# A change to a kernel

A Trainium2 kernel in raw Bass. Each change is traced through the code before it is run; then its result is given, and at the end why.

## The inputs

From the reference program:

~~~python
kernel_name = 'mk_xattn_ffn_d1_seqx_r8_6e47cb'
~~~

The reference program's inputs, by name, type and shape:

~~~text
x: float32 [4, 256, 128]
ctx_1024: float32 [4, 512, 128]
L0_xattn_cos: float32 [512, 32]
L0_xattn_sin: float32 [512, 32]
L0_xattn_ln_lat_g: float32 [128]
L0_xattn_ln_lat_b: float32 [128]
L0_xattn_ln_ctx_g: float32 [128]
L0_xattn_ln_ctx_b: float32 [128]
L0_xattn_Wq: float32 [128, 1024]
L0_xattn_Wkv: float32 [128, 2048]
L0_xattn_Wo: float32 [1024, 128]
L0_xattn_bo: float32 [128]
L0_ffn_gamma1: float32 [128]
L0_ffn_Wq: float32 [128, 128]
L0_ffn_bq: float32 [128]
L0_ffn_Wdown: float32 [128, 64]
L0_ffn_bdown: float32 [64]
L0_ffn_Wup: float32 [64, 256]
L0_ffn_bup: float32 [256]
L0_ffn_Wo: float32 [128, 128]
L0_ffn_bo: float32 [128]
L0_ffn_gamma2: float32 [128]
L0_ffn_Wg: float32 [128, 8]
L0_ffn_bg: float32 [8]
L0_ffn_We: float32 [8, 128, 128]
~~~

## The kernel

This version passes the check below. Parts that the changes do not touch are left out, as marked.

~~~python
import concourse.bass as bass
from concourse import mybir
from contextlib import ExitStack
fp32 = mybir.dt.float32
fp32r = mybir.dt.float32r
ALU = mybir.AluOpType
ACT = mybir.ActivationFunctionType
AX = mybir.AxisListType.X
NB = 4
NT = 256
NS = 512
D = 128
H = 16
DH = 64
HALF = DH // 2
INNER = H * DH
PAIRS = H // 2
NPAIR = NB * PAIRS
TT = NT // 128
SC = NS // 128
# ... lines 21 to 40 left out
LAST = NB - 1
# ... lines 42 to 72 left out
    "gate_exps": [(13, None)],
    "gates": [(14, "first")],
    "add_bias": [(1, 1)],
    "two_norms": [(2, 1)],
    "xl_bias": [(4, -1)],
    "products_1a": [(4, 1)],
    "products_1b": [(5, 1)],
    "weigh_1a": [(7, 0), (7, 1)],
    "weigh_1b": [(7, 1), (8, -1)],
    "mean_square": [(11, 1)],
    "sum_experts_0": [(16, 0)],
    "sum_experts_1a": [(16, 1)],
    "sum_experts_1b": [(17, 0)],
# ... lines 86 to 93 stand in the diff
        return (slot, place) == (NPAIR - 2, 1)
    last = NPAIR if step.startswith("weigh_1") else NPAIR - 1
    if b >= LAST - 1 and slot > last:
        return False
    return b < LAST and places[-1 if b == LAST - 1 else 0] == (slot - PAIRS * (b + 1), place)
def side_step(slot, pos):
    for b in range(NB):
        at = slot - PAIRS * (b + 1), pos
        name = POST_STEPS.get(at) if b < LAST else None
        if b == LAST - 2:
            name = LATE_STEPS.get(at, name)
        if name and (b < LAST - 1 or slot < NPAIR):
            return name, b
        name = PREP_STEPS.get((slot - PAIRS * (b - 1), pos)) if b else None
# ... lines 108 to 114 stand in the diff
    for slot in range(-KEYS_AHEAD, AFTER + 1):
        for at, pos in ((slot - 1, "c"), (slot, "a"), (slot, "b")):
            if side_step(at, pos) and at < AFTER:
                steps.append(side_step(at, pos))
    banks = {(name, b): k for name, b, k in TAIL_STEPS}
    steps += banks
    banks.update(FIRST_BANKS)
    order, used = {}, [0] * SIDE_BANKS
    for step in steps:
        k = banks.get(step, 0)
        order[step] = (k, used[k])
        used[k] += 1
    return order
SIDE = side_order()
def value_units(slot):
# ... lines 130 to 132 left out
    if p >= PAIRS - 2 and b + 1 < NB:
        first = 8 * (b + 1) + 2 * (p - (PAIRS - 2))
        return [first, first + 1]
    if 1 <= p <= 4 and 0 <= b < NB:
# ... lines 137 to 146 left out
def projections():
    units = []
    for slot in range(-KEYS_AHEAD, AFTER):
        if slot + KEYS_AHEAD < NPAIR:
            units.append(("keys", slot + KEYS_AHEAD))
        if 0 <= slot + 1 < NPAIR:
            units.append(("queries", slot + 1))
# ... lines 154 to 159 left out
def xattn_ffn(nc, x, ctx, cos, sin, ln_lat_g, ln_lat_b, ln_ctx_g, ln_ctx_b, Wq, Wkv, Wo, bo,
              gamma1, f_Wq, f_bq, f_Wdown, f_bdown, f_Wup, f_bup, f_Wo, f_bo, gamma2, f_Wg, f_bg, f_We, out):
    es = ExitStack()
    with es:
        def sb(name, shape, dt=fp32):
            return es.enter_context(nc.sbuf_tensor(name, shape, dt))
        def pb(name):
            return es.enter_context(nc.psum_tensor(name, [128, 512], fp32))
        def sem(name):
            return es.enter_context(nc.semaphore(name))
        x_in = sb("x_in", [128, NB * TT, D])
        ctx_in = sb("ctx_in", [128, 2, SC, D])
        cos_in = sb("cos_in", [128, SC, HALF])
        sin_in = sb("sin_in", [128, SC, HALF])
# ... lines 174 to 180 stand in the diff
        CTX_G, CTX_B, LAT_G, LAT_B, GAM1, GAM2 = (vec[:, i:i + 1] for i in range(6))
        bdown_c = sb("bdown_c", [L, 1])
        bo_r = sb("bo_r", [128, D])
        fbo_r = sb("fbo_r", [128, D])
        fbq_r = sb("fbq_r", [128, D])
# ... lines 186 to 191 stand in the diff
        wqS = sb("wqS", [128, 2, INNER], fp32r)
        wvS = sb("wvS", [128, 2, INNER], fp32r)
        wo = sb("wo", [128, PAIRS, D])
        fwq = sb("fwq", [128, D])
        fwdown = sb("fwdown", [128, L])
        fwup = sb("fwup", [L, 2 * D])
        fwkv = sb("fwkv", [L, 4 * D])
        fbkv = sb("fbkv", [128, 4 * D])
        fwo = sb("fwo", [128, D])
        fwg = sb("fwg", [128, NE])
        fwe = sb("fwe", [128, NE, D])
        fwg_less = sb("fwg_less", [128, NE])
        fbg_less = sb("fbg_less", [128, NE])
        c_stat = sb("c_stat", [128, SC, 6])
        c_mv = sb("c_mv", [128, SC, 2])
        c_rstd = sb("c_rstd", [128, SC])
        ctx_n = sb("ctx_n", [128, SC, D])
# ... lines 209 to 222 left out
        v = sb("v", [128, SC, INNER])
        e = sb("e", [128, 3, 2, SC, NT])
        u = sb("u", [128, PAIRS, NT])
        spread_f = u[:, :, 0:128]
        on = sb("on", [128, PAIRS, NT])
# ... lines 228 to 255 left out
        half_p = sb("half_p", [128, SC])
        sc = es.enter_context(nc.psum_tensor("sc", [128, 2, 512], fp32))
        sc_bank = [sc[:, h, :] for h in range(2)]
        own_bank = pb("own_bank")
        pj_k = [pb(f"pj_k{i}") for i in range(2)]
        pv_bank = pb("pv")
        sum_bank = pb("sums")
        q2_bank = own_bank[:, 0:D]
        att_bank = own_bank[:, NT:2 * NT].rearrange("p (h g) -> p h g", h=G)
        rec = sum_bank[:, NT:2 * NT]
        o2_bank = own_bank[:, D:2 * D]
        first_value_banks = [pv_bank, sum_bank] * 2
        side_banks = [pb("side")] + sc_bank + [own_bank] + pj_k + [pv_bank, sum_bank]
        ld = {n: sem(f"ld_{n}") for n in ("wk", "trig", "x", "wv", "wq", "bias", "wo", "ffn")}
# ... lines 270 to 276 stand in the diff
        s_wk = sem("s_wk")
        s_wq = sem("s_wq")
        s_wv = sem("s_wv")
        s_spread = sem("s_spread")
        s_kv_columns = sem("s_kv_columns")
        s_cstat = sem("s_cstat")
        s_crstd = sem("s_crstd")
        s_ctxn = sem("s_ctxn")
        s_lstat = sem("s_lstat")
        s_lrstd = sem("s_lrstd")
        s_latn = sem("s_latn")
        s_ctxT = sem("s_ctxT")
        s_latT = sem("s_latT")
# ... lines 290 to 356 left out
        own_pool = sem("own_pool")
# ... lines 358 to 372 left out
        def query_bank(j):
            return pj_k[PLACE["queries", j] % 2]
# ... lines 375 to 382 left out
        @block.sync
        def _(sp):
            x_v = x.rearrange("b (t p) d -> p (b t) d", p=128)
            ctx_v = ctx.rearrange("b (c p) d -> p (b c) d", p=128)
            out_v = out.rearrange("b (t p) d -> b p t d", p=128)
            def load_ctx(b):
                if b >= 2:
                    sp.wait_ge(s_ctxn, b - 1)
                sp.dma_start(ctx_in[:, b % 2, :, :], ctx_v[:, SC * b:SC * b + SC, :]).then_inc(ld_ctx[b], 16)
            def load_vec(columns):
                for i in columns:
                    col = (ln_ctx_g, ln_ctx_b, ln_lat_g, ln_lat_b, gamma1, gamma2)[i]
                    sp.dma_start(vec[:, i:i + 1], col.rearrange("(p a) -> p a", a=1)).then_inc(ld_vec[i], 16)
# ... lines 396 to 406 stand in the diff
                    sp.wait_ge(s_krot, j - 1)
                for r in range(4):
                    to, at = HALF * r, HALF * (r ^ 1)
                    if j or r < 2:
                        sp.dma_start(kswap[to:to + HALF, j % 2, :], ksin[at:at + HALF, j % 2, :])\
                            .then_inc(s_kswap[j % 2], 16)
            later = []
            for dst, src, name in (
                     (wo[:, :, :], Wo.rearrange("(g p) n -> p g n", p=128), "wo"), (fwq[:, :], f_Wq, "ffn"),
                     (fwdown[:, :], f_Wdown, "ffn"), (fwup[:, :], f_Wup, "ffn"), (fwo[:, :], f_Wo, "ffn"),
                     (fwg[:, :], f_Wg, "ffn"), (fwe[:, :, :], f_We.rearrange("e d f -> d e f"), "ffn"),
                     (bdown_c[:, :], f_bdown.rearrange("(p a) -> p a", a=1), "bias")):
                later.append((dst, src, name))
            for dst, row in ((bo_r, bo), (fbo_r, f_bo), (fbq_r, f_bq), (fbup_r, f_bup), (fbg_r, f_bg)):
                later.append((dst[:, :], row.rearrange("(a n) -> a n", a=1).to_broadcast([128, row.shape[0]]), "bias"))
            for j in range(NPAIR):
# ... lines 423 to 425 left out
                for dst, src, name in later[3 * j - 3:3 * j] if j else ():
                    sp.dma_start(dst, src).then_inc(ld[name], 16)
            for b in range(LAST):
                if b == LAST - 1:
                    sp.wait_ge(t_y[0], 1)
                    sp.dma_start(out_v[LAST, :, 0, :], x_in[:, TT * LAST, :]).then_inc(s_out, 16)
                sp.wait_ge(s_y, TT * (b + 1))
                sp.dma_start(out_v[b], x_in[:, TT * b:TT * b + TT, :]).then_inc(s_out, 16)
            sp.wait_ge(s_out, 16 * (LAST + TT))
        @block.tensor
        def _(pe):
# ... lines 437 to 440 left out
            def bank_free(kind, n):
# ... lines 442 to 446 left out
                elif kind == "queries":
# ... lines 448 to 460 left out
            def queries(j):
# ... lines 462 to 466 left out
                bank_free("queries", j)
                cols = slice(128 * p, 128 * p + 128)
                split3(query_bank(j)[:, 0:NT], wqS[:, 0, cols], wqS[:, 1, cols], latT[:, 0, :], latT[:, 1, :]).then_inc(s_qproj, 1)
            def values(n):
                b, unit = divmod(n, 8)
                half, c = divmod(unit, SC)
# ... lines 473 to 478 left out
                rows = slice(128 * c, 128 * c + 128)
                cols = slice(512 * half, 512 * half + 512)
                split3(value_bank(n)[:, :], ctxT[:, b % 2, 0, rows], ctxT[:, b % 2, 1, rows], wvS[:, 0, cols], wvS[:, 1, cols])\
                    .then_inc(s_vproj, 1)
            def scores(j, half):
# ... lines 484 to 488 left out
                for c in range(2):
                    chunk = slice(128 * (2 * half + c), 128 * (2 * half + c) + 128)
                    for k_part, q_part in ((0, 0), (0, 1), (1, 0)):
                        for h in range(2):
                            rows = slice(DH * h, DH * h + DH)
                            last = nc.tensor.matmul(sc[:, h, c * NT:(c + 1) * NT], ks[rows, j % 3, k_part, chunk],
                                                    qs[rows, j % 2, q_part, :], start=(k_part + q_part == 0),
                                                    stop=(k_part == 1))
                last.then_inc(s_score, 1)
            def times_values(j):
# ... lines 499 to 505 left out
                for c in range(SC):
                    for h in range(2):
                        col = 128 * p + DH * h
                        last = nc.tensor.matmul(outputs_bank(j)[DH * h:DH * h + DH, 0:NT], v[:, c, col:col + DH],
                                                e[:, j % 3, h, c, :], start=(c == 0), stop=(c == SC - 1))
                last.then_inc(s_pv, 1)
            def sums(j):
# ... lines 513 to 520 left out
                n = SC
# ... lines 522 to 532 left out
            def transposes(side, tiles):
                for t, tile in enumerate(tiles):
                    last = nc.tensor.transpose(side[:, 128 * t:128 * t + 128], tile, ident[:, :])
                return last
            def bank_ready(name, b, k, n):
                if n:
                    pe.wait_ge(s_side_free[k], n)
                if (name, b) in FIRST_STEPS:
# ... lines 541 to 547 left out
                elif k == 7:
                    pe.wait_ge(s_recS, NB)
                elif k >= 4:
                    pe.wait_ge(s_qlo, NPAIR)
                    pe.wait_ge(s_kmul, 2 * NPAIR)
                    pe.wait_ge(s_v, 8 * NB)
            def bias_first(name):
                k, n = SIDE[name, LAST]
                bank_ready(name, LAST, k, n)
                nc.tensor.matmul(side_banks[k][:, 0:D], ident[:, :], fbq_r[:, :], start=True, stop=False)
            def side_product(name, b):
# ... lines 559 to 561 left out
                tiles = [int(tile)] if tile else range(TT)
                source = {"query_down": "h_T", "query": "h_T", "down": "h_T", "out_proj2": "o_T",
                          "gate": "h2_T", "keyval2": "down" if tile else None}.get(name)
                adds = name == "out_proj2" and b >= LAST - 1
                if source and not adds:
                    pe.wait_ge(*taken(f"{source}/{tile}" if tile else source, b))
                def columns(t):
                    return slice(0, D) if tile else slice(t * D, (t + 1) * D)
                def residual_first(width, addend):
                    nc.tensor.matmul(side[:, 0:width], ident[:, :], addend, start=True, stop=False)
                    pe.wait_ge(*taken(f"{source}/{tile}" if tile else source, b))
                bank_ready(name, b, k, n)
                if name == "ctx_T":
# ... lines 575 to 584 stand in the diff
                elif name.startswith("norm"):
                    if name == "norm0":
                        pe.wait_ge(s_recS, b + 1)
                    if name == "norm0" and b == 0:
                        pe.wait_ge(s_spread, 1)
                    for i in range(2):
                        p = 2 * int(name[4]) + i
                        dst = side[:, i * NT:(i + 1) * NT]
                        last = nc.tensor.matmul(dst, spread[:, p, :], recS[:, 1, :], start=True, stop=True)
                elif name == "out_proj":
                    if b == 0:
                        pe.wait_ge(ld["wo"], 16)
                    if tile == "0":
                        pe.wait_ge(s_xb, b + 1)
                    for t in tiles:
                        if tile:
                            nc.tensor.matmul(side[:, 0:D], ident[:, :], x_in[:, TT * b + t, :], start=True, stop=False)
# ... lines 602 to 612 left out
                elif name == "query_down":
                    if b == 0:
                        pe.wait_ge(ld["ffn"], 16 * 6)
# ... lines 616 to 636 left out
                elif name in ("logits", "outputs"):
                    n, width = (GD, NT) if name == "logits" else (G, D)
                    for i in range(n):
                        if i % (n // 2) == 0:
                            pe.wait_ge(t_prod if name == "logits" else t_prod2, 2 * i // n + 1)
                        last = nc.tensor.matmul(side[:, 0:width], ident[:, :], prod[:, 0, width * i:width * i + width],
# ... lines 643 to 667 left out
                elif name == "gate":
                    for t in tiles:
                        at = 0 if tile else t * NE
                        if b >= LAST - 1:
                            nc.tensor.matmul(side[:, at:at + NE], ident[:, :], fbg_less[:, :], start=True, stop=False)
# ... lines 673 to 685 left out
            def keep_busy(count, bank):
                for _ in range(count):
                    nc.tensor.matmul(bank[:, 0:128], ident[:, :], ident[:, :], start=True, stop=True)
            for name, b in FIRST_STEPS[:3]:
                keep_busy(WARM_UP[name], pv_bank)
                side_product(name, b)
            for slot in range(-KEYS_AHEAD, NPAIR - 2):
                if slot + KEYS_AHEAD < NPAIR:
                    if slot != 0:
                        keys(slot + KEYS_AHEAD)
                    if slot == 1 - KEYS_AHEAD:
                        keep_busy(WARM_UP["lat_T"], pv_bank)
                        side_product("lat_T", 0)
                    if slot == -1:
                        keep_busy(WARM_UP["queries"], pv_bank)
                elif slot + 1 < NPAIR:
                    queries(slot + 1)
                side_at(slot - 1, "c")
                if queries_ahead(slot):
                    queries(slot + 1)
                if slot == 0:
                    keep_busy(WARM_UP["scores"], pv_bank)
                if 0 <= slot < NPAIR:
                    scores(slot, 0)
# ... lines 710 to 713 left out
                if 0 <= slot + 1 < NPAIR and slot + KEYS_AHEAD < NPAIR and not queries_ahead(slot):
                    queries(slot + 1)
# ... lines 716 to 726 left out
                if 0 <= slot < NPAIR:
                    scores(slot, 1)
# ... lines 729 to 732 left out
            scores(j, 0)
            queries(j + 1)
            sums(j - 1)
            scores(j, 1)
            side_at(j, "a")
            scores(j + 1, 0)
            side_at(j + 1, "a")
            scores(j + 1, 1)
            times_values(j - 1)
            side_product("moe3", LAST - 2)
            sums(j + 1)
            times_values(j)
            times_values(j + 1)
            for name, b, k in TAIL_STEPS[1:]:
                if b == LAST and name in BIASES_AT:
                    bias_first(BIASES_AT[name])
                side_product(name, b)
        @block.scalar
        def _(act):
            def own(ins):
                own.n += 1
# ... lines 754 to 761 stand in the diff
                if j >= 3:
                    act.wait_ge(s_score, 2 * (j - 3) + 2)
                nc.scalar.activation(ks[:, j % 3, 0, :], krot[:, j % 2, :], ACT.Copy).then_inc(s_khi, 1)
            def query_hi(j):
                act.wait_ge(s_qproj, j + 1)
                if j >= 2:
                    act.wait_ge(s_score, 2 * (j - 2) + 2)
                nc.scalar.activation(qs[:, j % 2, 0, :], query_bank(j)[:, 0:NT], ACT.Copy).then_inc(s_qhi, 1)
            def value_copy(n):
                b, unit = divmod(n, 8)
                half, c = divmod(unit, SC)
                act.wait_ge(s_vproj, n + 1)
                if b:
                    act.wait_ge(s_pv, PAIRS * (b - 1) + (PAIRS // 2 if half == 0 else PAIRS))
                nc.scalar.activation(v[:, c, 512 * half:512 * half + 512], value_bank(n)[:, :], ACT.Copy).then_inc(s_v, 1)
            def exps(j, half):
# ... lines 778 to 781 left out
                nc.scalar.activation(e[:, j % 3, :, 2 * half:2 * half + 2, :].rearrange("p h c n -> p h (c n)"),
                                     sc[:, :, :], ACT.Exp, scale=SCALE).then_inc(s_exp, 1)
            def attention_copy(j):
# ... lines 785 to 787 left out
                nc.scalar.activation(u[:, j % PAIRS, :], outputs_bank(j)[:, 0:NT], ACT.Copy).then_inc(s_u, 1)
            def side_taken(slot, pos):
                step = side_step(slot, pos)
                if step:
                    take(*step)
            def take(name, b):
                k = SIDE[name, b][0]
                side, free = side_banks[k], s_side_free[k]
                whole = name
                name, _, tile = name.partition("/")
                at = slice(0, D) if tile else slice(0, NT)
                to = slice(D * int(tile), D * int(tile) + D) if tile else slice(0, NT)
                if name == "ctx_T":
                    act.wait_ge(*made(name, b))
                    if b == 0:
                        act.wait_ge(ld_vec[0], 16)
                        act.wait_ge(ld_vec[1], 16)
                    else:
                        act.wait_ge(s_ctxT, b)
                    nc.scalar.activation(ctxT_f[:, :], side[:, :], ACT.Identity, scale=CTX_G, bias=CTX_B)\
# ... lines 808 to 815 stand in the diff
                        act.wait_ge(ld_vec[2], 16)
                        act.wait_ge(ld_vec[3], 16)
                    else:
                        act.wait_ge(s_latT, b)
                    nc.scalar.activation(latT_f[:, :], side[:, 0:NT], ACT.Identity, scale=LAT_G, bias=LAT_B)\
                        .then_inc(free, 1)
                elif name == "h_T":
                    if b == 0:
                        act.wait_ge(ld_vec[4], 16)
                    act.wait_ge(*made(whole, b))
                    nc.scalar.activation(hT[:, to], side[:, at], ACT.Copy, scale=GAM1).then_inc(free, 1)
                elif name == "down":
                    act.wait_ge(*made(whole, b))
                    nc.scalar.activation(dT[:, to], side[0:L, at], ACT.Identity, bias=bdown_c[:, :]).then_inc(free, 1)
                elif name == "query_down":
                    if b == 0:
                        act.wait_ge(ld["bias"], 16 * 6)
# ... lines 833 to 835 left out
                elif name == "o_T":
                    act.wait_ge(*made(whole, b))
                    nc.scalar.activation(oT[:, to], side[:, at], ACT.Copy).then_inc(free, 1)
                elif name == "h2_T":
# ... lines 840 to 842 left out
                    nc.scalar.activation(h2T[:, to], side[:, at], ACT.Copy, scale=GAM2).then_inc(free, 1)
                elif name.startswith("moe"):
                    t, half = divmod(int(name[3]), 2)
                    if name == "moe0":
                        if b:
                            scale_gates(b)
                        act.wait_ge(s_gate, TT * (b + 1))
                    if half == 0 and b:
                        act.wait_ge(s_y, TT * (b - 1) + t + 1)
                    act.wait_ge(*made(name, b))
                    for i in range(4):
                        last = nc.scalar.activation(moe[:, t, 4 * half + i, :], side[:, D * i:D * i + D], ACT.Copy,
                                                    scale=gate[:, t, 4 * half + i:4 * half + i + 1])
# ... lines 856 to 863 stand in the diff
            act.wait_ge(s_kmul, 1)
            for r in (2, 3):
                to, at = HALF * r, HALF * (r ^ 1)
                act.dma_start(kswap[to:to + HALF, 0, :], ksin[at:at + HALF, 0, :]).then_inc(s_kswap[0], 16)
            act.wait_ge(ld["wq"], 16)
            nc.scalar.activation(wqS[:, 0, :], wq_in, ACT.Copy).then_inc(s_wqhi, 1)
            take("lat_T", 0)
            def weight_exps(b, t):
                if b < LAST:
                    act.wait_ge(s_attm, TT * b + t + 1)
                elif t == 0:
                    act.wait_ge(*taken("logits", LAST))
                else:
                    act.wait_ge(s_attm, TT * LAST + 1)
                a = weights(b, t).rearrange("p h g -> p (h g)")
                nc.scalar.activation(a, a, ACT.Exp, scale=SCALE2).then_inc(s_atte, 1)
            def scale_gates(b):
# ... lines 881 to 883 left out
                for i in range(TT):
                    nc.scalar.activation(gate[:, i, :], gl[:, i, :], ACT.Copy, scale=gden[:, i:i + 1]).then_inc(s_gate, 1)
            def order_columns():
                act.wait_ge(ld["ffn"], 16 * 6)
                act.wait_ge(ld["bias"], 16 * 6)
                for src, dst in ((fwup, fwkv), (fbup_r, fbkv)):
                    of_heads = src[:, :].rearrange("p (g c) -> p g c", g=G)
                    for i in range(4):
                        part = of_heads[:, :, GD:2 * GD] if i % 2 else of_heads[:, :, 0:GD]
                        to = dst[:, D * i:D * i + D]
                        to = to.rearrange("p (c g) -> p g c", g=G) if i in (1, 2) else to.rearrange("p (g c) -> p g c", g=G)
                        nc.scalar.activation(to, part, ACT.Copy).then_inc(s_kv_columns, 1)
                for src, dst in ((fwg, fwg_less), (fbg_r, fbg_less)):
                    nc.scalar.activation(dst[:, :], src[:, :], ACT.Copy, scale=-1.0).then_inc(s_kv_columns, 1)
            def second_layer(slot, place):
                for b in range(NB):
# ... lines 900 to 906 left out
            def gate_exps(slot):
                for b in range(NB):
                    if stands("gate_exps", b, slot, None):
                        gate_exps_of(b)
            def first_residual(t):
                bank = side_banks[SIDE[f"out_proj/{t}", LAST][0]]
                act.wait_ge(t_stat, t + 1)
                nc.scalar.activation(x_in[:, TT * LAST + t, :], bank[:, 0:D], ACT.Copy).then_inc(t_row, 1)
            def from_bank(name, dst):
                k = SIDE[name, LAST][0]
                act.wait_ge(*made(name, LAST))
                nc.scalar.activation(dst, side_banks[k][:, 0:dst.shape[1]], ACT.Copy).then_inc(s_side_free[k], 1)
# ... lines 919 to 922 left out
            def copy_residual(name, b, dst):
                bank = side_banks[SIDE[name, b][0]]
                return nc.scalar.activation(dst, bank[:, 0:dst.shape[1]], ACT.Copy)
            def root_norm(t):
# ... lines 927 to 929 left out
                return nc.scalar.activation(hn2[:, t, :], xl[:, b % 2, t, :], ACT.Copy, scale=rr2[:, t:t + 1])
# ... lines 931 to 935 left out
            def root_norm_tile(t):
                k = SIDE[f"out_proj2/{t}", LAST][0]
                act.wait_ge(t_rr2, t + 1)
                nc.scalar.activation(hn2[:, t, :], side_banks[k][:, 0:D], ACT.Copy, scale=rr2[:, t:t + 1])\
                    .then_inc(s_side_free[k], 1)
            def gate_exps_from(name, b, t):
                at = 0 if "/" in name else NE * t
                return nc.scalar.activation(gl[:, t, :], side_banks[SIDE[name, b][0]][:, at:at + NE], ACT.Exp,
                                            bias=gmax[:, t:t + 1], scale=-1.0, accum_out=gden[:, t:t + 1])
# ... lines 945 to 947 left out
            def weigh(t, experts):
# ... lines 949 to 952 left out
                for i in experts:
                    nc.scalar.activation(moe[:, t, i, :], side[:, D * (i - 4):D * (i - 4) + D], ACT.Copy,
                                         scale=gate_last[:, t, i:i + 1]).then_inc(t_weigh, 1)
# ... lines 956 to 1004 left out
            take("moe3", LAST - 2)
# ... lines 1006 to 1009 left out
            take("h_T/0", LAST)
            first_residual(1)
            take("down/0", LAST)
            from_bank("query/0", q2[:, :])
            take("h_T/1", LAST)
            take("down/1", LAST)
            take("o_T", before)
# ... lines 1017 to 1023 left out
            take("h2_T", before)
# ... lines 1025 to 1027 left out
            take("moe0", before)
            take("moe1", before)
            take("o_T/0", LAST)
            second_square(0)
            second_residual(0)
            take("o_T/1", LAST)
            root_norm_tile(0)
            second_square(1)
            take("h2_T/0", LAST)
# ... lines 1037 to 1039 left out
            take("h2_T/1", LAST)
# ... lines 1041 to 1044 left out
            act.dma_start(out.rearrange("b (t p) d -> b p t d", p=128)[LAST, :, 1, :], x_in[:, TT * LAST + 1, :])\
                .then_inc(s_out, 16)
        def products(engine, b, t, hh):
            q_v = second_queries(b, t).rearrange("p (h d) -> p h d", h=G)[:, 8 * hh:8 * hh + 8, :]
            k_v = kv2[:, t, 0:D].rearrange("p (g c) -> p g c", g=G)
            return engine.tensor_tensor(
                prod[:, t, 1024 * hh:1024 * hh + 1024].rearrange("p (h g d) -> p h g d", h=G // 2, g=G),
                q_v.unsqueeze(2).to_broadcast([128, G // 2, G, GD]),
                k_v.unsqueeze(1).to_broadcast([128, G // 2, G, GD]), ALU.mult)
        def weighted_values(engine, b, t, hh):
            v_v = kv2[:, t, D:2 * D].rearrange("p (c g) -> p c g", g=G)
            return engine.tensor_tensor(
                prod[:, t, 1024 * hh:1024 * hh + 1024].rearrange("p (h d g) -> p h d g", h=G // 2, d=GD),
                weights(b, t)[:, 8 * hh:8 * hh + 8, :].unsqueeze(2).to_broadcast([128, G // 2, GD, G]),
                v_v.unsqueeze(1).to_broadcast([128, G // 2, GD, G]), ALU.mult)
        def first_products(engine, part):
# ... lines 1061 to 1063 left out
            return engine.tensor_tensor(
                prod[:, 0, 1024 * part:1024 * part + 1024].rearrange("p (d h g) -> p d h g", h=G, g=G),
                q_v.unsqueeze(3).to_broadcast([128, GD // 2, G, G]),
                k_v.unsqueeze(2).to_broadcast([128, GD // 2, G, G]), ALU.mult)
        def first_weighted_values(engine, part):
# ... lines 1069 to 1071 left out
            return engine.tensor_tensor(
                prod[:, 0, 1024 * part:1024 * part + 1024].rearrange("p (g h d) -> p g h d", h=G, d=GD),
                w_v.unsqueeze(3).to_broadcast([128, G // 2, G, GD]),
                v_v.unsqueeze(2).to_broadcast([128, G // 2, G, GD]), ALU.mult)
        def add_residuals(engine, queue, t):
            queue.wait_ge(s_mix, sum(MIXED[:t + 1]))
            row = x_in[:, TT * LAST + t, :]
            return engine.tensor_tensor(row, row, xl[:, LAST % 2, t, :], ALU.add)
        @block.vector
        def _(dve):
# ... lines 1082 to 1086 left out
            def split_lo(dst, whole, hi):
                return nc.vector.tensor_tensor(dst, whole, f(hi), ALU.subtract)
# ... lines 1089 to 1093 left out
                    last = nc.vector.bn_aggr(mv[:, t, :], stat[:, t, :])
                return last
            def normalise(dst, src, mv, rstd, n):
                for t in range(n):
                    last = nc.vector.tensor_scalar(dst[:, t, :], src[:, t, :], mv[:, t, 0:1], rstd[:, t:t + 1],
                                                   ALU.subtract, ALU.mult)
                return last
            def ctx_statistics(b):
                dve.wait_ge(ld_ctx[b], 16)
                statistics(c_mv, c_stat, [ctx_in[:, b % 2, c, :] for c in range(SC)]).then_inc(s_cstat, 1)
            def ctx_normalise(b):
                dve.wait_ge(s_crstd, b + 1)
                if b:
# ... lines 1107 to 1114 stand in the diff
                if b:
                    dve.wait_ge(*made("lat_T", b - 1))
                normalise(lat_2, x_in[:, TT * b:TT * b + TT, :], l_mv, l_rstd, TT).then_inc(s_latn, 1)
            def split_ctxT(b):
                dve.wait_ge(*taken("ctx_T", b))
                if b >= 2:
                    dve.wait_ge(s_kproj, PAIRS * (b - 1))
                    dve.wait_ge(s_vproj, 8 * (b - 1))
                hi, lo = ctxT[:, b % 2, 0, :], ctxT[:, b % 2, 1, :]
                own(nc.vector.tensor_copy(hi, ctxT_f[:, :]))
                split_lo(lo, ctxT_f[:, :], hi).then_inc(s_ctxT, 1)
            def split_latT(b):
                dve.wait_ge(*taken("lat_T", b))
# ... lines 1128 to 1131 left out
            def key_products(j):
                if j == 0:
                    dve.wait_ge(*taken("sin_T", 0))
# ... lines 1135 to 1137 left out
                for dst, trig in ((ksin, sinT), (kcos, cosT)):
                    nc.vector.tensor_tensor(dst[:, j % 2, :], key_bank(j)[:, :], trig[:, :], ALU.mult).then_inc(s_kmul, 1)
# ... lines 1140 to 1151 left out
            def reciprocals(b):
# ... lines 1153 to 1156 left out
                nc.vector.scalar_tensor_tensor(recS[:, 1, :], f(recS[:, 0, :]), odd[:, :], rec,
                                               ALU.mult, ALU.subtract).then_inc(s_recS, 1)
            def tokens(b):
                return x_in[:, TT * b:TT * b + TT, :]
            def side_taken(slot, pos):
                step = side_step(slot, pos)
                if step and step[0] != "out_proj":
                    take(*step)
# ... lines 1165 to 1168 left out
            def square_sums(ss, src):
                for t in range(TT):
                    last = nc.vector.tensor_tensor_reduce(out=hn2[:, t, :], in0=src[:, t, :], in1=src[:, t, :], scale=1.0,
                                                          scalar=0.0, op0=ALU.mult, op1=ALU.add,
                                                          accum_out=ss[:, t:t + 1])
                return last
            def take(name, b):
                k = SIDE[name, b][0]
                side, free = side_banks[k], s_side_free[k]
                if name.startswith("norm"):
# ... lines 1179 to 1183 left out
                    nc.vector.tensor_tensor(flat(on[:, 2 * i:2 * i + 2, :]), flat(u[:, 2 * i:2 * i + 2, :]),
                                            side[:, :], ALU.mult).then_inc(free, 1)
                elif name == "out_proj":
                    dve.wait_ge(s_xb, b + 1)
                    dve.wait_ge(*made(name, b))
                    nc.vector.tensor_tensor(flat(tokens(b)), side[:, 0:NT], flat(tokens(b)), ALU.add)\
                        .then_inc(free, 1)
                elif name == "query_down":
                    if b == 0:
                        dve.wait_ge(ld["bias"], 16 * 6)
# ... lines 1194 to 1197 left out
                    nc.vector.tensor_tensor(q2[:, :], side[:, D:2 * D], fbq_r[:, :], ALU.add).then_inc(free, 1)
                elif name == "keyval2":
# ... lines 1200 to 1202 left out
                    nc.vector.tensor_tensor(kv2[:, :, :], side[:, :].rearrange("p (t n) -> p t n", t=TT),
                                            fbkv[:, 0:2 * D].unsqueeze(1).to_broadcast([128, TT, 2 * D]), ALU.add).then_inc(free, 1)
                    dve.wait_ge(*taken(name, b))
                elif name == "out_proj2":
                    dve.wait_ge(s_xlb, b + 1)
                    dve.wait_ge(*made(name, b))
                    nc.vector.tensor_tensor(flat(xl[:, b % 2, :, :]), side[:, 0:NT], flat(xl[:, b % 2, :, :]), ALU.add)\
                        .then_inc(free, 1)
                    dve.wait_ge(*taken(name, b))
                    square_sums(ss2, xl[:, b % 2, :, :]).then_inc(s_ss2, 1)
                elif name == "gate":
                    dve.wait_ge(*made(name, b))
                    nc.vector.tensor_tensor(gl[:, :, :], side[:, 0:TT * NE].rearrange("p (t n) -> p t n", t=TT),
                                            twice(fbg_r), ALU.add).then_inc(free, 1)
# ... lines 1217 to 1225 left out
            def sum_logits(b, t, hh):
                pr = prod[:, t, 1024 * hh:1024 * hh + 1024].rearrange("p (h g d) -> p h g d", h=G // 2, g=G)
# ... lines 1228 to 1240 left out
            def divide_first():
                k = SIDE["outputs", LAST][0]
                dve.wait_ge(*made("outputs", LAST))
                nc.vector.tensor_tensor(outputs(0), side_banks[k][:, 0:D].rearrange("p (h d) -> p h d", h=G),
                                        aden[:, 0, :].unsqueeze(2).to_broadcast([128, G, GD]), ALU.mult)\
# ... lines 1246 to 1251 left out
            def norm_tile(t):
# ... lines 1253 to 1255 left out
                nc.vector.tensor_scalar(hn[:, t, :], side_banks[k][:, 0:D], f_mv[:, t, 0:1], rr1[:, t:t + 1],
                                        ALU.subtract, ALU.mult).then_inc(s_side_free[k], 1)
# ... lines 1258 to 1261 left out
            def gates_tile(t):
                dve.wait_ge(*taken(f"gate/{t}", LAST))
                own(nc.vector.reciprocal(gden[:, t:t + 1], gden[:, t:t + 1]))
                nc.vector.tensor_scalar(gate_last[:, t, :], gl[:, t, :], gden[:, t:t + 1], None, ALU.mult).then_inc(t_gate, 1)
# ... lines 1266 to 1278 left out
            def mix_tile(t, experts):
                dve.wait_ge(t_x2, t + 1)
                dve.wait_ge(t_gate, t + 1)
                for i in experts:
                    row = xl[:, LAST % 2, t, :] if i % 2 else x_in[:, TT * LAST + t, :]
# ... lines 1284 to 1290 left out
                    nc.vector.scalar_tensor_tensor(row, side[:, D * (i % 4):D * (i % 4) + D], gate_last[:, t, i:i + 1], row,
                                                   ALU.mult, ALU.add).then_inc(s_mix, 1)
            def mix_before():
# ... lines 1294 to 1297 left out
                for i in range(NE):
                    name = f"moe{2 + i // 4}"
                    row = xl[:, b % 2, 1, :] if i % 2 else x_in[:, TT * b + 1, :]
# ... lines 1301 to 1307 left out
                    nc.vector.scalar_tensor_tensor(row, side_banks[k][:, D * (i % 4):D * (i % 4) + D],
                                                   gate[:, 1, i:i + 1], row, ALU.mult, ALU.add)\
                        .then_inc(s_side_free[k] if i % 4 == 3 else s_mix_before, 1)
            def last_batches():
# ... lines 1312 to 1316 left out
                for i in range(4):
                    take(f"norm{i}", LAST)
# ... lines 1319 to 1359 left out
                row = x_in[:, TT * LAST + 1, :]
# ... lines 1361 to 1369 left out
            def reduce_half(t, hh):
                pr = prod[:, t, 1024 * hh:1024 * hh + 1024].rearrange("p (h d g) -> p h d g", h=G // 2, d=GD)
                return nc.vector.tensor_reduce(raw_outputs()[:, 8 * hh:8 * hh + 8, :], pr, AX, ALU.add)
            def divide_outputs(t):
                return nc.vector.tensor_tensor(outputs(t), raw_outputs(),
                                               aden[:, t, :].unsqueeze(2).to_broadcast([128, G, GD]), ALU.mult)
# ... lines 1376 to 1389 left out
            def root_norm(b):
                dve.wait_ge(s_rr2, b + 1)
                for t in range(TT):
                    last = nc.vector.tensor_scalar(hn2[:, t, :], xl[:, b % 2, t, :], rr2[:, t:t + 1], None, ALU.mult)
                last.then_inc(s_hn2, 1)
            def second_layer(slot, when):
                for b in range(NB):
# ... lines 1397 to 1418 left out
                    if stands("weigh_0a", b, slot, when):
                        weight_sums(b, 0)
                        weighted_values(nc.vector, b, 0, 0)
                    if stands("weigh_0b", b, slot, when):
                        own(weighted_values(nc.vector, b, 0, 1))
                    if stands("weigh_sum_1", b, slot, when):
                        weight_sums(b, 1)
                    if stands("reduce_0", b, slot, when):
                        reduce_outputs(0)
                    if stands("reduce_1", b, slot, when):
                        dve.wait_ge(s_prod2, b + 1)
                        reduce_outputs(1).then_inc(s_o2, 1)
                    if stands("root_norm", b, slot, when):
                        root_norm(b)
# ... lines 1433 to 1447 stand in the diff
            key_products(1)
            tokens_normalise(0)
            dve.wait_ge(s_wqhi, 1)
            split_lo(wqS[:, 1, :], wq_in, wqS[:, 0, :]).then_inc(s_wq, 1)
            split_latT(0)
            key_lo(0)
            query_lo(0)
            for slot in range(-KEYS_AHEAD, AFTER):
                b, p = divmod(slot, PAIRS)
                more = 0 <= b < NB - 1
                if 1 <= slot <= PAIRS:
                    add_chunks(slot - 1, 1)
                side_taken(slot - 1, "c")
# ... lines 1461 to 1465 left out
                if slot == 0:
                    dve.wait_ge(s_const, 3)
                    nc.vector.tensor_copy(spread[:, :, :], spread_f[:, :, :]).then_inc(s_spread, 1)
                    own(nc.vector.tensor_reduce(odd[:, :], ident.rearrange("p (a two) -> p two a", two=2)[:, 1, :],
# ... lines 1470 to 1481 left out
                if 0 <= b < NB - 2 and p == 4:
# ... lines 1483 to 1494 left out
                if p == 2 and 1 <= b <= NB:
                    take("out_proj", b - 1)
# ... lines 1497 to 1502 left out
        def _(pool):
# ... lines 1504 to 1508 left out
            def inverse_root(dst, var, eps):
                own(nc.gpsimd.tensor_scalar_add(dst, var, eps))
                return nc.gpsimd.tensor_tensor(dst, dst, half_p[:, 0:dst.shape[1]], ALU.pow)
# ... lines 1512 to 1514 left out
            def two_norms(dst, var, eps):
                own(nc.gpsimd.tensor_scalar(dst, var, 1.0 + eps, LN_EPS * eps, ALU.mult, ALU.add))
                return nc.gpsimd.tensor_tensor(dst, dst, half_p[:, 0:dst.shape[1]], ALU.pow)
            def tokens_rstd(b):
                pool.wait_ge(s_lstat, b + 1)
                two_norms(l_rstd[:, :], l_mv[:, :, 1], LN_EPS).then_inc(s_lrstd, 1)
            def mean_square_root(dst, ss):
                own(nc.gpsimd.tensor_scalar(dst[:, :], ss[:, :], 1.0 / D, RMS_EPS, ALU.mult, ALU.add))
                return nc.gpsimd.tensor_tensor(dst[:, :], dst[:, :], half_p[:, 0:TT], ALU.pow)
            nc.gpsimd.memset(half_p[:, :], -0.5)
            own(nc.gpsimd.memset(ident[:, :], 0.0))
            nc.gpsimd.affine_select(out=ident[:, :], in_=ident[:, :], compare_op=ALU.not_equal, fill=1.0, base=0,
# ... lines 1527 to 1532 stand in the diff
                                        pattern=[[-8, PAIRS // 2], [-64, 2], [-32, 2], [0, DH]], channel_multiplier=1))
            nc.gpsimd.affine_select(out=sp_v, in_=sp_v, compare_op=ALU.not_equal, fill=-1.0, base=-1,
                                    pattern=[[-8, PAIRS // 2], [-64, 2], [-32, 2], [0, DH]], channel_multiplier=1)\
                .then_inc(s_const, 1)
            ctx_rstd(0)
            tokens_rstd(0)
            pool.wait_ge(s_wvhi, 1)
            nc.gpsimd.tensor_tensor(wvS[:, 1, :], wv_in, f(wvS[:, 0, :]), ALU.subtract).then_inc(s_wv, 1)
            def rotate(j):
                pool.wait_ge(s_kmul, 2 * j + 2)
                pool.wait_ge(s_kswap[j % 2], 64 * (j // 2 + 1))
                if j >= 2:
# ... lines 1545 to 1551 left out
            def second_norm(b):
                pool.wait_ge(s_ss2, b + 1)
                mean_square_root(rr2, ss2).then_inc(s_rr2, 1)
                tokens = x_in[:, TT * b:TT * b + TT, :]
                nc.gpsimd.tensor_tensor(tokens, tokens, xl[:, b % 2, :, :], ALU.add).then_inc(s_x23, 1)
            def last_residual(t):
                row = xl[:, LAST % 2, t, :]
                own(nc.gpsimd.tensor_scalar(row, x_in[:, TT * LAST + t, :], f_mv[:, t, 0:1], f_rstd[:, t:t + 1],
                                            ALU.subtract, ALU.mult))
                nc.gpsimd.tensor_tensor(row, row, fbo_r[:, :], ALU.add).then_inc(t_xlb, 1)
            def last_batches():
# ... lines 1563 to 1584 left out
                row = x_in[:, TT * before, :]
# ... lines 1586 to 1594 left out
                row = x_in[:, TT * before + 1, :]
# ... lines 1596 to 1600 left out
                row = x_in[:, TT * LAST, :]
# ... lines 1602 to 1605 left out
            def root_norm_tile(t):
                one = slice(t, t + 1)
                pool.wait_ge(t_ss2, t + 1)
                own(nc.gpsimd.tensor_scalar(rr2[:, one], ss2[:, one], 1.0 / D, RMS_EPS, ALU.mult, ALU.add))
                nc.gpsimd.tensor_tensor(rr2[:, one], rr2[:, one], half_p[:, 0:1], ALU.pow).then_inc(t_rr2, 1)
            def add_experts(b, t, counts):
                pool.wait_ge(*taken(f"moe{2 * t + 1}", b))
                pool.wait_ge(s_moe, 6 * (TT * b + t + 1))
                for n in counts:
                    if n:
                        own(nc.gpsimd.tensor_tensor(moe[:, t, 0:n, :], moe[:, t, 0:n, :], moe[:, t, n:2 * n, :], ALU.add))
                    else:
                        nc.gpsimd.tensor_tensor(x_in[:, TT * b + t, :], x_in[:, TT * b + t, :], moe[:, t, 0, :], ALU.add)\
# ... lines 1619 to 1621 left out
            def second_layer(slot, part):
                for b in range(NB):
                    if stands("add_bias", b, slot, part):
                        if b == 0:
                            pool.wait_ge(ld["bias"], 16 * 6)
                        pool.wait_ge(s_latn, b + 1)
                        tokens = x_in[:, TT * b:TT * b + TT, :]
# ... lines 1629 to 1660 left out
            for slot in range(-KEYS_AHEAD, AFTER):
# ... lines 1662 to 1671 left out
                if 0 <= b < NB - 1:
# ... lines 1673 to 1699 left out
~~~

## The check

Each version is built for the chip and then run in the instruction-level simulator with its race detector on. The run must end, and the outputs must be finite and agree with the reference within bounds. A version can fail by a data race, a semaphore race, a deadlock, NaN or inf, wrong values, a read of memory that it has not written, or a refusal by the build. The simulator fills memory that was never written with NaN and refuses most reads of bytes that still belong to an earlier tile. The race detector takes semaphore waits and drains, with what follows from them, as order. Queue order serves between TensorE's matmuls and transposes, except in the row-tile case below; on another engine it does not order a compute instruction's write after an earlier compute instruction's read, whatever the distance. It also counts as data races, when nothing orders them, two engines on one PSUM bank and 32-partition quadrant, reads included; two matmuls from different row tiles of one tiling mode into one bank and quadrant; and two Pool instructions in which different Q7 cores both read or both write the same 16 partitions, the cores being counted from each operand's start partition. A wait on an engine's compute instruction covers its earlier compute instructions. Most reads of SBUF or PSUM bytes last written under another tensor's name are refused, padding included.

## Change 1, to the kernel above

~~~diff
--- before.py
+++ after.py
@@ -86,8 +86,8 @@
 }
 MIXED = [6, 4]
 PREP_STEPS = {(3, "b"): "ctx_T", (6, "a"): "lat_T"}
-WARM_UP = {"cos_T": 11, "ctx_T": 0, "sin_T": 4, "lat_T": 10, "queries": 6, "scores": 6}
-FIRST_STEPS = [("cos_T", 0), ("ctx_T", 0), ("sin_T", 0), ("lat_T", 0)]
+WARM_UP = {"ctx_T": 13, "cos_T": 0, "sin_T": 0, "lat_T": 10, "queries": 6, "scores": 6}
+FIRST_STEPS = [("ctx_T", 0), ("cos_T", 0), ("sin_T", 0), ("lat_T", 0)]
 def stands(step, b, slot, place):
     places = OWN_STEPS[step]
     if step == "add_bias" and b == LAST:
@@ -108,7 +108,7 @@
         if name:
             return name, b
     return None
-FIRST_BANKS = {("cos_T", 0): 3, ("lat_T", 0): 3}
+FIRST_BANKS = {("cos_T", 0): 3, ("sin_T", 0): 2, ("lat_T", 0): 3}
 SIDE_BANKS = 8
 def side_order():
     steps = list(FIRST_STEPS)
@@ -174,7 +174,6 @@
         prod = sb("prod", [128, TT, G * G * GD])
         wk_in, wv_in = (prod[:, 0, i * INNER:(i + 1) * INNER] for i in range(2))
         wq_in = prod[:, 1, 0:INNER]
-        trig4 = prod[:, 1, INNER:2 * INNER].rearrange("p (w c r i) -> p w c r i", w=2, c=SC, r=4)
         cosT = sb("cosT", [128, NS])
         sinT = sb("sinT", [128, NS])
         vec = sb("vec", [128, 6])
@@ -186,6 +185,7 @@
         fbup_r = sb("fbup_r", [128, 2 * D])
         fbg_r = sb("fbg_r", [128, NE])
         ident = sb("ident", [128, 128])
+        sign = sb("sign", [128, 1])
         sum_rows = sb("sum_rows", [128, 56])
         spread = sb("spread", [128, PAIRS, 128], fp32r)
         wkA = sb("wkA", [128, 2, INNER], fp32r)
@@ -270,7 +270,8 @@
         ld_ctx = [sem(f"ld_ctx{b}") for b in range(NB)]
         ld_vec = [sem(f"ld_vec{i}") for i in range(6)]
         s_const = sem("s_const")
-        s_trig = sem("s_trig")
+        s_sign = sem("s_sign")
+        ld_tokens = sem("ld_tokens")
         s_wkhi = sem("s_wkhi")
         s_wqhi = sem("s_wqhi")
         s_wvhi = sem("s_wvhi")
@@ -396,11 +397,12 @@
             load_ctx(0)
             sp.dma_start(wk_in, Wkv[:, 0:INNER]).then_inc(ld["wk"], 16)
             load_vec((0, 1))
-            sp.dma_start(x_in[:, :, :], x_v).then_inc(ld["x"], 16)
+            sp.dma_start(x_in[:, 0:TT, :], x_v[:, 0:TT, :]).then_inc(ld["x"], 16)
             sp.dma_start(wq_in, Wq).then_inc(ld["wq"], 16)
             sp.dma_start(wv_in, Wkv[:, INNER:2 * INNER]).then_inc(ld["wv"], 16)
             load_vec((2, 3, 4, 5))
             load_ctx(1)
+            sp.dma_start(x_in[:, TT:NB * TT, :], x_v[:, TT:NB * TT, :]).then_inc(ld_tokens, 16)
             def swap_halves(j):
                 sp.wait_ge(s_kmul, 2 * j + 1)
                 if j >= 2:
@@ -575,10 +577,13 @@
                     pe.wait_ge(s_ctxn, b + 1)
                     last = transposes(side, [ctx_n[:, c, :] for c in range(SC)])
                 elif name in ("cos_T", "sin_T"):
-                    which = int(name == "sin_T")
                     pe.wait_ge(s_const, 1)
-                    pe.wait_ge(s_trig, 4 * (which + 1))
-                    last = transposes(side, [trig4[:, which, c, :, :].rearrange("p r i -> p (r i)") for c in range(SC)])
+                    pe.wait_ge(ld["trig"], 32)
+                    rows = cos_in if name == "cos_T" else sin_in
+                    for c in range(SC):
+                        for r in range(4):
+                            last = nc.tensor.matmul(side[HALF * r:HALF * r + HALF, 128 * c:128 * c + 128], rows[:, c, :],
+                                                    ident[:, :], start=True, stop=True)
                 elif name == "lat_T":
                     pe.wait_ge(s_latn, b + 1)
                     last = transposes(side, [lat_2[:, t, :] for t in range(TT)])
@@ -754,8 +759,8 @@
                 ins.then_inc(own_act, 1)
                 act.wait_ge(own_act, own.n)
             own.n = 0
-            act.dma_start(cos_in[:, :, :], cos.rearrange("(c p) i -> p c i", p=128)).then_inc(ld["trig"], 16)
-            act.dma_start(sin_in[:, :, :], sin.rearrange("(c p) i -> p c i", p=128)).then_inc(ld["trig"], 16)
+            act.dma_start(cos_in[:, :, :], cos.rearrange("(p c) i -> p c i", c=SC)).then_inc(ld["trig"], 16)
+            act.dma_start(sin_in[:, :, :], sin.rearrange("(p c) i -> p c i", c=SC)).then_inc(ld["trig"], 16)
             act.preload_act_table(ACT.Exp)
             def key_hi(j):
                 act.wait_ge(s_krot, j + 1)
@@ -808,8 +813,13 @@
                         .then_inc(free, 1)
                 elif name in ("cos_T", "sin_T"):
                     act.wait_ge(*made(name, b))
-                    dst = cosT if name == "cos_T" else sinT
-                    nc.scalar.activation(dst[:, :], side[:, :], ACT.Copy).then_inc(free, 1)
+                    dst = (cosT if name == "cos_T" else sinT)[:, :].rearrange("q (p c) -> q c p", c=SC)
+                    if name == "cos_T":
+                        nc.scalar.activation(dst, side.rearrange("q (c p) -> q c p", c=SC), ACT.Copy).then_inc(free, 1)
+                    else:
+                        act.wait_ge(s_sign, 1)
+                        nc.scalar.activation(dst, side.rearrange("q (c p) -> q c p", c=SC), ACT.Copy,
+                                             scale=sign[:, :]).then_inc(free, 1)
                 elif name == "lat_T":
                     act.wait_ge(*made(name, b))
                     if b == 0:
@@ -856,8 +866,8 @@
                         last.then_inc(free if i == 3 else s_moe, 1)
             act.wait_ge(ld["wk"], 16)
             nc.scalar.activation(wkA[:, 0, :], wk_in, ACT.Copy).then_inc(s_wkhi, 1)
+            take("ctx_T", 0)
             take("cos_T", 0)
-            take("ctx_T", 0)
             take("sin_T", 0)
             act.wait_ge(ld["wv"], 16)
             nc.scalar.activation(wvS[:, 0, :], wv_in, ACT.Copy).then_inc(s_wvhi, 1)
@@ -1107,8 +1117,8 @@
                     dve.wait_ge(*made("ctx_T", b - 1))
                 normalise(ctx_n, ctx_in[:, b % 2, :, :], c_mv, c_rstd, SC).then_inc(s_ctxn, 1)
             def tokens_statistics(b):
-                if b == 0:
-                    dve.wait_ge(ld["x"], 16)
+                if b < 2:
+                    dve.wait_ge(ld_tokens if b else ld["x"], 16)
                 statistics(l_mv, l_stat, [x_in[:, TT * b + t, :] for t in range(TT)]).then_inc(s_lstat, 1)
             def tokens_normalise(b):
                 dve.wait_ge(s_lrstd, b + 1)
@@ -1433,15 +1443,9 @@
                     if stands("gates", b, slot, when):
                         gate_sums(b)
             ctx_statistics(0)
-            dve.wait_ge(ld["trig"], 32)
-            for r in range(4):
-                nc.vector.tensor_copy(trig4[:, 0, :, r, :], cos_in[:, :, :]).then_inc(s_trig, 1)
             ctx_normalise(0)
             dve.wait_ge(s_wkhi, 1)
             split_lo(wkA[:, 1, :], wk_in, wkA[:, 0, :]).then_inc(s_wk, 1)
-            for r in range(4):
-                nc.vector.tensor_scalar(trig4[:, 1, :, r, :], sin_in[:, :, :], 1.0 if r % 2 == 0 else -1.0,
-                                        None, ALU.mult).then_inc(s_trig, 1)
             split_ctxT(0)
             tokens_statistics(0)
             key_products(0)
@@ -1527,6 +1531,9 @@
                                     pattern=[[-1, 128]], channel_multiplier=1).then_inc(s_const, 1)
             own(nc.gpsimd.memset(sum_rows[:, :], 0.0))
             nc.gpsimd.memset(sum_rows[:, 24:32], 1.0).then_inc(s_const, 1)
+            for r in range(4):
+                last = nc.gpsimd.memset(sign[HALF * r:HALF * r + HALF, :], 1.0 if r % 2 == 0 else -1.0)
+            last.then_inc(s_sign, 1)
             own(nc.gpsimd.memset(spread_f[:, :, :], 0.0))
             sp_v = spread_f[:, :, :].rearrange("k (i q) (h c) -> k i q h c", q=2, h=2)
             own(nc.gpsimd.affine_select(out=sp_v, in_=sp_v, compare_op=ALU.not_equal, fill=-1.0, base=0,
~~~

### Trace

1. Hunks in order.
- `FIRST_STEPS` becomes ctx_T, cos_T, sin_T, lat_T; `WARM_UP` counts change.
- `FIRST_BANKS` adds sin_T on side bank 2.
- `trig4` is removed; `sign` [128,1] is added.
- `s_trig` is replaced by `s_sign` and `ld_tokens`.
- The x load is split: batch 0 on `ld["x"]`, batches 1 to 3 on `ld_tokens`.
- PE makes cos_T and sin_T by 16 matmuls each from `cos_in`/`sin_in`, after `ld["trig"]` 32.
- The cos/sin loads use `(p c) i -> p c i`.
- ACT copies to cosT/sinT with rearranged patterns; sin is scaled by `sign`.
- ACT takes ctx_T before cos_T.
- `tokens_statistics` waits on `ld_tokens` for b = 1.
- The DVE `trig4` block is removed.
- Pool has four new memsets of `sign`.

2. Banks and counts. `side_banks = [side] + sc_bank + [own_bank] + pj_k + [pv_bank, sum_bank]`, so 0 is side, 1 and 2 are sc, 3 is own_bank.
- Before: cos (3,0), ctx (0,0), sin (0,1), lat (3,1).
- After: ctx (0,0), cos (3,0), sin (2,0), lat (3,1).
Later users of bank 0 drop by one and those of bank 2 rise by one, all derived from `SIDE`. A tail step on bank 2 waits `s_side_free[2]` at n, and the sin copy's `.then_inc(free, 1)` supplies the new first count. The bodies of `made` and `taken` and lines 541 to 547 are left out.

3. Does PE's `scores(0, 0)` overwrite `sc[:, 1]` while ACT still reads sin_T from it? The waits of `scores` (484 to 488) are left out. The printed data chain runs as follows. `key_products(0)` has `dve.wait_ge(*taken("sin_T", 0))`, then increments `s_kmul`. Pool `rotate` waits `s_kmul` 2j+2, `key_hi` waits `s_krot`, and `scores` reads `ks`. Whichever wait guards `ks` descends from the ACT read of bank 2. The exps read `sc` later on ACT, behind the score matmuls. This closes through `taken("sin_T", 0)`.

4. Is cosT ordered before DVE reads it? ACT now issues ctx, cos, sin. The wait on `taken("sin_T", 0)` covers ACT's earlier instructions by the check's rule, so the cos copy is included. PE's lat_T on bank 3 waits `s_side_free[3]` at 1, which the cos copy increments.

5. Values. Before, `cos_in[p, c]` held position 128c+p. The transpose gave `side[32r+i, 128c+p]` = cos[128c+p, i], so cosT column s held position s.
After, `cos_in[p, c]` holds position 4p+c. The matmul computes lhsT.T @ rhs with lhsT = `rows[:, c, :]` [128,32] and rhs = `ident`, giving out[i, n] = cos[4n+c, i] at `side[32r+i, 128c+n]`.
The source `q (c p) -> q c p` reads element (c,p) at 128c+p. The destination `q (p c) -> q c p` writes it at column 4p+c.
- c=0, p=0: column 0, position 0.
- c=1, p=2: side column 130, column 9, position 9.
- c=3, p=127: side column 511, column 511, position 511.
The layout equals the old one. `sign` is +1 on partitions 0-31 and 64-95 and -1 on 32-63 and 96-127, as `1.0 if r % 2 == 0 else -1.0` was per r. A product with an identity gives the inputs to within the precision of an fp32 matmul.

6. Legality and PSUM bits. The outputs start at partitions 0, 32, 64 and 96 with 32 rows. The Trainium skill, "TensorE: Matmul & The Clock Gate", states that the output's start partition is the column tile, at multiples of 32, and reports a 4×4 packing of 32-wide tiles. The same page carries a note that quadrant 3 is not supported in its XBUS table; r = 3 uses column tile 96, so a refusal there is a residual risk and not a shown fault. K is 128 for all 16, so they share one row tile and queue order serves. Each has `start=True, stop=True`; the clearing touches bits only, per the Trainium skill, "PSUM — Partial Sum Buffer", so columns written at c=0 keep their data. The 16 outputs cover 128×512, so the ACT read meets no unwritten element. `Copy` with a pointer scale has the form of `ACT.Copy, scale=GAM1`; `sign` is fp32 [128,1] in SBUF from partition 0. The strided write steps 4 elements within a row of 512.

7. PE waits. `pe.wait_ge(ld["trig"], 32)` is the full count of two DMAs of 16. ctx_T now goes first and its branch waits only on `s_ctxn`, but it reads `ident`. Who orders that? `keep_busy` on `pv_bank` reads `ident` before any side step, both before and after the change, so a wait must stand in lines 673 to 685, which are left out. A printed chain also covers ctx_T: `s_ctxn` follows `dve.wait_ge(s_crstd, b + 1)`, and Pool's `ctx_rstd(0)` comes after the `affine_select` on `ident`.

8. Removed DVE block. It takes away `dve.wait_ge(ld["trig"], 32)` and the `s_trig` increments. DVE's printed code no longer reads `cos_in` or `sin_in`. New neighbours: `ctx_statistics(0)` then `ctx_normalise(0)`, ordered through `s_cstat` and `s_crstd`; `split_lo(wkA...)` then `split_ctxT(0)`, on different tensors. `prod[:, 1, 1024:2048]` is now first written by `products` with hh = 1, before its sums read it.

9. Deadlock? PE ctx_T needs `s_ctxn` from DVE and Pool, neither waiting on PE for b = 0. ACT waits in turn on `ld["wk"]`, made ctx, made cos, made sin, `s_sign`, the same order in which PE produces them. Pool reaches `s_sign` with no outside wait. The DVE's `split_ctxT(0)` waits on taken ctx_T, ACT's second step. No cycle forms.

10. Pool memsets of `sign`. The check counts cores from each operand's start partition, so each 32-partition memset uses cores 0 and 1. r=0 writes 0-31, r=1 32-63, r=2 64-95, r=3 96-127. No 16-partition block is written by two instructions. The neighbours write `sum_rows` and `spread_f`, other tensors. The increment on the last memset covers the earlier three, and ACT waits `s_sign` 1 before its read.

11. Split x load. `ld_tokens` has one DMA, 16. `tokens_statistics(1)` waits on it; b = 2, 3 follow on the DVE queue behind that wait. Pool's `add_bias` write of `x_in` waits `s_latn` b+1, which follows the statistics of batch b. PE's read waits `s_xb`, and ACT's `first_residual` waits `t_stat`, both downstream. Slices 0:2 and 2:8 are disjoint and cover all 8 tiles. The extra DMA on the sync queue carries no wait. Two added semaphores less one removed is a small change.

12. Weighing. No step shows a certain fault. The possible ones, in order met: a refusal of the 32-column matmul at partition 96, the unseen `FIRST_STEPS` branch of `bank_ready`, and the unseen waits of `scores`. The riskiest new access is sin_T in the second score bank, closed by `dve.wait_ge(*taken("sin_T", 0))` upstream of `ks`. The forecast is that this version passes.

Verdict before the run: it passes the check (chance of passing: 77 in 100).

### Result

The version failed with a data race.

~~~text
RaceCondition: Serialization hazard (Pool instruction with Q7 core 2 writing SBUF partitions 32-47 then Pool instruction with Q7 core 0 writing SBUF partitions 32-47): the earlier instruction is Pool instruction #10 and engine Pool is only synchronized with Pool instructions through #9 when the current instruction issues; two Q7 cores both reading, or both writing, the same 16 SBUF partitions at the same time can corrupt data and hang the Pool engine (seen on trn2 hardware). Make the Pool engine wait for the earlier instruction's completion before it issues the current one.
Earlier instruction:
I-4337 :  PL Memset wait:S[own_pool]>=2 out=[dt.float32@sum_rows_set+24:[[56, 128], [1, 8]]] mode=Const constant=1065353216  update:S[s_const]++1
Current instruction:
I-4339 :  PL Memset out=[dt.float32@sign_set+32:[[1, 32], [1, 1]]] mode=Const constant=3212836864 
~~~

## Trying a fix

The message's earlier instruction, Pool #10 (I-4337), is `memset(sum_rows[:, 24:32], 1.0)`; starting at partition 0, its core 2 writes partitions 32-47. The current one, I-4339, is the added `sign` memset with r = 1; its cores count from partition 32, so core 0 writes 32-47. Pool's last wait, `own_pool>=2`, reaches only #9, the zeroing of `sum_rows`. Separate tensors do not help, because the hazard goes by partitions. r = 2 and 3 differ likewise from I-4337, and the full-width `own(nc.gpsimd.memset(spread_f[:, :, :], 0.0))` meets the same clash after them, since `own` waits only behind its instruction. A repair needs a Pool wait on each side of the group: `s_const` at 2 counts I-4337's increment, and `s_sign` at 1 covers all four memsets.

~~~diff
--- before.py
+++ after.py
@@ -1532,7 +1532,9 @@
             own(nc.gpsimd.memset(sum_rows[:, :], 0.0))
             nc.gpsimd.memset(sum_rows[:, 24:32], 1.0).then_inc(s_const, 1)
+            pool.wait_ge(s_const, 2)
             for r in range(4):
                 last = nc.gpsimd.memset(sign[HALF * r:HALF * r + HALF, :], 1.0 if r % 2 == 0 else -1.0)
             last.then_inc(s_sign, 1)
+            pool.wait_ge(s_sign, 1)
             own(nc.gpsimd.memset(spread_f[:, :, :], 0.0))
             sp_v = spread_f[:, :, :].rearrange("k (i q) (h c) -> k i q h c", q=2, h=2)
~~~

The two waits close both boundaries; the four `sign` memsets write disjoint partitions and need none between them. Both waits count increments already issued on Pool, so neither can deadlock, and the third `s_const` increment follows the wait on 2. No count or space changes. The remaining risk is a fault that this early stop hid: the 32-column matmuls, sin_T in the second score bank, or a left-out reader of the later `x_in` tiles. Chance of passing: 82 in 100.

The patched version passed the check.

The run confirms that the two waits together satisfy the check; neither ran alone, and the patched version was not run on a chip. They cure the fault, keep the whole change, and give up only overlap between the `sign` memsets and the Pool memsets on either side. "A repair needs a Pool wait on each side" holds only while partial memsets stay on Pool, and there an explicit drain would serve in place of either wait. The clash with `spread_f` comes from the code, since the message names another pair.

## Why change 1 failed

The deciding rule comes from the check: two unordered Pool instructions may not have different Q7 cores both read or both write the same 16 partitions, whichever tensors they name. Before the change, the printed memsets around this place all start at partition 0, so each partition kept one core and no pair of them met the rule.

The message says such pairs can corrupt data and hang Pool, as seen on trn2 hardware. The Trainium skill, "GPSIMD Engine Reference", confirms that consecutive Pool instructions do not hold the cores together.

The trace in hindsight. Step 10 went wrong. It counted the cores correctly ("each 32-partition memset uses cores 0 and 1") and then compared the four memsets only with each other: "No 16-partition block is written by two instructions." That sentence is false once the neighbours are counted. They were dismissed with "The neighbours write `sum_rows` and `spread_f`, other tensors." The step assumed that the rule needs a shared tensor, but the check words it by partitions and cores alone.

The printed code showed the fault. `memset(sum_rows[:, 24:32], 1.0).then_inc(s_const, 1)` is not wrapped in `own`, and the sign loop of the failing version has no wait before or after it.

Step 12's "No step shows a certain fault" inherited the error. Its three residual risks concern lines that the patched version keeps, and the check accepted them there, the matmul at partition 96 included.

To carry over. When a change adds or moves a Pool compute instruction, or takes away a wait between two, map cores to 16-partition blocks from each operand's start partition. Do so for that instruction and for every Pool instruction, before and after, that no wait on the earlier one's completion separates from it, whatever tensors they name. Where different cores both read or both write one block, the pair needs such a wait or an explicit drain.
